# A change to a kernel

A Trainium2 kernel in raw Bass. Each change is traced through the code before it is run; then its result is given, and at the end why.

## The inputs

From the reference program:

~~~python
kernel_name = 'mk_adaln_ffn_d2_seqx_r8_380e8b'
~~~

The reference program's inputs, by name, type and shape:

~~~text
x: float32 [128, 32, 512]
cond_128: float32 [128, 128]
fside_S_0: float32 [32]
L0_cond_W0: float32 [128, 128]
L0_cond_b0: float32 [128]
L0_cond_W1: float32 [128, 128]
L0_cond_b1: float32 [128]
L0_cond_W2: float32 [128, 8]
L0_cond_b2: float32 [8]
L0_cond_weight: float32 [8, 32, 32, 1]
L0_cond_bias_k: float32 [8, 32]
L0_ffn_W_base: float32 [512, 512]
L0_ffn_b_base: float32 [512]
L0_ffn_lora_A: float32 [16, 8, 512]
L0_ffn_lora_B: float32 [16, 512, 8]
L0_ffn_router_W: float32 [16, 512]
L0_ffn_router_b: float32 [16]
L0_ffn_domain_prior: float32 [16]
L0_ffn_active: int32 [4]
L1_cond_weight: float32 [32, 8, 9]
L1_cond_c_weight: float32 [32, 128]
L1_ffn_base_W: float32 [512, 512]
L1_ffn_gate_W: float32 [28, 512]
L1_ffn_lora_A: float32 [28, 8, 512]
L1_ffn_lora_B: float32 [28, 512, 8]
~~~

## The kernel

This version passes the check below. Parts that the changes do not touch are left out, as marked.

~~~python
import numpy as np
import concourse.bass as bass
from concourse import mybir
from contextlib import ExitStack
P = 128
BATCH, CH, D = 128, 32, 512
BT = P // CH
NT = BATCH // BT
HC = D // P
NPH, NQ = 4, D // 4
GROUPS, GC, TAPS = 4, 8, 9
CG = BT * GROUPS
WIN = 12
KIM = WIN * GC
KC = KIM + BT
NQP = NQ + 2
E0, ACT0, R = 16, 4, 8
L0N = ACT0 * R
ZS = R + 1
Z0N = ACT0 * ZS
E1 = 28
L1N = E1 * R
H1N = L1N + E1
HB = L1N // 2
K1 = HB
K0 = 3 * L0N + 5
MK = 8
UA = 3
PHASED_OUT = True
SCALING = 2.0
EPS = 1e-12
UNROLL, LAG = 4, 2
C_COND, C_W0, C_W1, C_W2, C_B2, C_B0, C_B1, C_FS, C_CW = 0, 128, 256, 384, 392, 400, 401, 402, 434
C_END = C_CW + CH
class Tile:
    def __init__(self, i, c):
        self.i, self.c = i, c
    def __add__(self, n):
        return Tile(self.i, self.c + n)
    def n(self):
        return self.c if self.i is None else self.i * UNROLL + self.c
    def mod(self, m):
        return self.c % m
    def over(self, m):
        return self.c // m if self.i is None else self.i * (UNROLL // m) + self.c // m
    def count(self, of=1, part=1):
        return self.c * of + part if self.i is None else self.i * (UNROLL * of) + (self.c * of + part)
    def live(self):
        return self.i is not None or 0 <= self.c < NT
def steps(engine, step, first, last, loop_from, loops):
    for c in range(first, loop_from):
        step(Tile(None, c))
    with engine.Fori(0, loops) as i:
        for u in range(UNROLL):
            step(Tile(i, loop_from + u))
    for c in range(loop_from + loops * UNROLL, last + 1):
        step(Tile(None, c))
def build(nc, x, xt, pack, kw, rows_a, rows_b, router, active, b_base, w0, w1, a1, b1, wc, out):
    f32, f32r, i32, u32 = mybir.dt.float32, mybir.dt.float32r, mybir.dt.int32, mybir.dt.uint32
    ALU = mybir.AluOpType
    ACT = mybir.ActivationFunctionType
    X = mybir.AxisListType.X
    ctx = ExitStack()
    with ctx:
        def sb(name, shape, dt=f32):
            return ctx.enter_context(nc.sbuf_tensor(name, shape, dt))
        def pb(name, banks=1):
            return ctx.enter_context(nc.psum_tensor(name, [P, banks * 512], f32))
        def sem(name):
            return ctx.enter_context(nc.semaphore(name))
        scratch = nc.dram_tensor("x1_scratch", (NT, P, NPH, NQP), f32, kind="Internal").ap()
# ... lines 72 to 83 left out
        w1_hi = sb("w1_hi", [P, HC, D], f32r)
        w1_lo = sb("w1_lo", [P, HC, D], f32r)
# ... lines 86 to 89 left out
        b1_hi = sb("b1_hi", [K1, 2, D], f32r)
        b1_lo = sb("b1_lo", [K1, 2, D], f32r)
# ... lines 92 to 138 left out
        x1 = sb("x1", [P, 4, NPH, NQP])
        win = sb("win", [KC, 2, CG, NQ])
        c1 = sb("c1", [P, D])
        c1_hi = sb("c1_hi", [P, 2, NPH, P], f32r)
        c1_lo = sb("c1_lo", [P, 2, NPH, P], f32r)
# ... lines 144 to 156 left out
        g1t_hi = sb("g1t_hi", [K1, 2, P], f32r)
        g1t_lo = sb("g1t_lo", [K1, 2, P], f32r)
        y_sb = sb("y_sb", [P, 2, D])
        p_u, p_y0, p_chy, p_t = pb("p_u", 2), pb("p_y0", 2), pb("p_chy", 3), pb("p_t")
        p_cv, p_h1, p_y1 = p_chy[:, 0:512], p_chy[:, 512:1024], p_chy[:, 1024:1536]
# ... lines 162 to 164 left out
        NY = D // 2
        ZA, ZB, ZE = 512 - Z0N - NY, 512, 512 + NY
        HALVES = {"a": (slice(ZA, ZB), slice(0, Z0N + NY)), "b": (slice(ZB, ZE), slice(Z0N + NY, Z0N + D))}
# ... lines 168 to 177 left out
        y_stored = [sem(f"y_stored{n}") for n in range(2)]
# ... lines 179 to 214 left out
        g1_tr, g1t_hi_done, g1t_lo_done = sem("g1_tr"), sem("g1t_hi_done"), sem("g1t_lo_done")
        y1_mm, y_done = sem("y1_mm"), sem("y_done")
        x_v = x.rearrange("(t b) c h -> t (b c) h", b=BT)
        out_v = out.rearrange("(t b) c h -> t (b c) h", b=BT)
        windows = scratch.rearrange("t (a i) f q -> t (i f) a q", i=GC)
        block = ctx.enter_context(nc.Block())
        def is_last(tile):
            return tile.i is None and tile.c == NT - 1
        def at(tile, c):
            return tile.i is None and tile.c == c
        def y1_bank(tile):
            return p_u[:, 0:512] if is_last(tile) else p_y1
        def after(eng, semaphore, tile, ahead=0, of=1, part=1):
            t = tile + ahead
            if t.live():
                eng.wait_ge(semaphore, t.count(of, part))
        def after_dma(eng, semaphores, tile, ahead=0, count=16):
            t = tile + ahead
            if t.live():
                m = len(semaphores)
                eng.wait_ge(semaphores[t.mod(m)], (t.over(m) + 1) * count)
        p_mlp, p_vrow = p_y0[:, 512:512 + P], p_y0[:, 680:680 + ACT0]
        p_am, p_att, p_beta0 = p_t[:, 0:MK], p_t[0:MK, P:2 * P], p_t[:, 2 * P:2 * P + NT]
        p_beta1 = p_cv[:, 0:CH]
        p_rs0, p_rsw0 = p_cv[:, 0:Z0N], {"a": p_cv[:, Z0N:Z0N + NY], "b": p_t[:, 0:NY]}
        def by_phases(a):
            return a[:].rearrange("p (a r o) -> p a r o", r=NPH, o=GC)
        def by_group(a):
            return a.rearrange("p r (a o) -> p a r o", o=GC)
        def mix_blocks(tiles, n, b):
            rows = slice(b * CH, (b + 1) * CH)
            return (mix[rows, tiles, b * CH + n:(b + 1) * CH:BT],
                    p_mix[n * CH:(n + 1) * CH, :].rearrange("p (m t b) -> p t b m", b=BT, t=NT)[:, tiles, b])
        RAW = CH // BT * BATCH // 2
        def raw_blocks(n, b):
            rows = slice(b * CH, (b + 1) * CH)
            return (mix[rows, REST, b * CH + n:(b + 1) * CH:BT],
                    mix_raw[n * CH:(n + 1) * CH, :].rearrange("p (m t b) -> p t b m", b=BT, t=NT)[:, REST, b])
        def by_slot(z):
            return z.rearrange("p (s n) -> p s n", n=ZS)
        FIRST, REST = slice(0, UNROLL), slice(UNROLL, NT)
        W0_ORDER = (0, 2, 1, 3)
        MIX_FIRST, MIX_REST = BT * BT // 2, BT * BT
        @block.sync
        def _(sp):
            def load_w0(c):
                sp.dma_start(w_sb[:, c, :], w0[:, c * D:(c + 1) * D]).then_inc(ld_w0[c], 16)
            def load_xt(t):
                sp.dma_start(xt_sb[:, t % 4, :], xt[t]).then_inc(xt_loaded[t % 4], 16)
# ... lines 264 to 297 left out
            def load_x(s):
                after(sp, x1_done, s, -2)
                sp.dma_start(x_sb[:, (s + 2).mod(4), :], x_v[(s + 2).n()]).then_inc(x_loaded[(s + 2).mod(4)], 16)
            def load_next_xt(s):
                t = s + 5
                after(sp, xt_lo_done, t, -4)
                sp.dma_start(xt_sb[:, t.mod(4), :], xt[t.n()]).then_inc(xt_loaded[t.mod(4)], 16)
            def step(s):
                if (s + -1).live():
# ... lines 307 to 309 left out
                    for j in range(WIN // NPH):
                        rows = slice(j * NPH * GC, (j + 1) * NPH * GC)
                        sp.dma_start(win[rows, v.mod(2)], windows[v.n()][:, :, j:j + NQ]).then_inc(win_loaded[v.mod(2)], 16)
                if (s + 2).live():
                    load_x(s)
                if (s + 5).live():
                    load_next_xt(s)
                if (s + -3).live():
                    v = s + -3
                    after(sp, y_done, v)
                    sp.dma_start(out_v[v.n()], y_sb[:, v.mod(2), :]).then_inc(y_stored[v.mod(2)], 16)
                if s.live():
                    after(sp, x1_done, s)
                    sp.dma_start(scratch[s.n()], x1[:, s.mod(4)]).then_inc(x1_stored[s.mod(4)], 16)
            steps(sp, step, 0, NT + 2, 3, 6)
            for n in range(2):
                sp.wait_ge(y_stored[n], 16 * NT // 2)
        @block.gpsimd
        def _(pool):
            pool.memset(ident[:], 0.0).then_inc(zeroed_id, 1)
            pool.iota(iota_e_i[:], pattern=[[1, E1]], base=0, channel_multiplier=0).then_inc(iotas_done, 1)
            pool.wait_ge(zeroed_id, 1)
            pool.affine_select(out=ident[:], in_=ident[:], compare_op=ALU.not_equal, fill=1.0, base=0,
                               pattern=[[-1, P]], channel_multiplier=1).then_inc(ident_done, 1)
            pool.memset(kw_sb[:], 0.0).then_inc(kw_zeroed, 1)
            pool.memset(att_t[:], 0.0).then_inc(att_t_zeroed, 1)
# ... lines 336 to 344 left out
            for f in range(2):
                pool.memset(x1[:, :, :, f * (NQP - 1):f * (NQP - 1) + 1], 0.0).then_inc(x1_padded, 1)
            def zero_mix(groups):
                for n in groups:
                    pool.memset(mix[:, n * UNROLL:(n + 1) * UNROLL, :], 0.0).then_inc(mix_zeroed, 1)
# ... lines 350 to 356 left out
            pool.wait_ge(vlog_done, 1)
            pool.tensor_tensor(vall[:], prior_log[:], rt_sb[:, 0], ALU.add).then_inc(vall_done, 1)
            pool.wait_ge(vall_done, 1)
            for k in range(ACT0):
                pool.tensor_copy(vact[:, k:k + 1], vall[:, bass.ds(experts[k], 1)]).then_inc(vact_done, 1)
            zero_mix(range(3, NT // UNROLL))
            def z_row(t):
                after(pool, z0_done, t, -2)
                pool.tensor_tensor(z_add[:, t.mod(2)], rs0[:], beta0[:, t.n(), :].to_broadcast([P, Z0N]), ALU.mult).then_inc(z_mul_done, 1)
                after(pool, z_mul_done, t)
                logits = z_add[:, t.mod(2)].rearrange("p (s n) -> p s n", n=ZS)[:, :, R]
                pool.tensor_tensor(logits, logits, vrow[:], ALU.add).then_inc(z_add_done, 1)
                after(pool, z_add_done, t)
            def late_mix(blocks):
                for k in blocks:
                    pool.tensor_copy(*raw_blocks(k // BT, k % BT)).then_inc(mix_rest_done, 1)
                    pool.wait_ge(mix_rest_done, k + 1)
            pool.wait_ge(mix_zeroed, NT // UNROLL)
            pool.wait_ge(raw_act_done, 2)
            late_mix(range(0, 2))
# ... lines 377 to 380 left out
            def step(s):
# ... lines 382 to 396 left out
                if s.live():
# ... lines 398 to 401 left out
                    pool.tensor_copy(wc_sb[KIM:KC, s.mod(2)].rearrange("b g (r o) -> b g r o", r=NPH),
                                     beta1_rows[KIM:KC, s.n(), :].rearrange("b (g o) -> b g o", g=GROUPS).unsqueeze(2)
                                     .to_broadcast([BT, GROUPS, NPH, GC])).then_inc(wc_beta_done, 1)
            steps(pool, step, 0, NT + 1, 3, 6)
        @block.scalar
        def _(act):
            act.dma_start(rt_sb[:], router.rearrange("p (a e) -> p a e", a=2)).then_inc(ld_rt, 16)
            def xt_high(t):
                after_dma(act, xt_loaded, t)
                after(act, u_mm["a"], t, -2)
                after(act, u_mm["b"], t, -2)
                nc.scalar.copy(xt_hi[:, t.mod(2)], xt_sb[:, t.mod(4)]).then_inc(xt_hi_done, 1)
            def mix_high(t):
                if t.i is None and t.c in (0, UNROLL):
                    if t.c == 0:
                        act.wait_ge(mix_act_done, MIX_FIRST)
                        act.wait_ge(mix_dve_done, MIX_FIRST)
                    else:
                        act.wait_ge(mix_rest_done, MIX_REST)
                after(act, mixed_mm, t, -4)
                nc.scalar.copy(mix_hi[:, t.mod(4)], mix[:, t.n(), :]).then_inc(mixt_hi_done, 1)
            def u_high(t, half):
                banks, cols = HALVES[half]
                after(act, u_mm[half], t)
                after(act, mixed_mm, t, -4)
                nc.scalar.copy(u_hi[:, t.mod(4), cols], p_u[:, banks]).then_inc(u_hi_done[half], 1)
            def mix_copies(tiles, ns):
                for n in ns:
                    for b in range(BT):
                        nc.scalar.copy(*mix_blocks(tiles, n, b)).then_inc(mix_act_done, 1)
            def raw_copied(n):
                half = slice(n * RAW, (n + 1) * RAW)
                nc.scalar.copy(mix_raw[:, half], p_mix[:, half]).then_inc(raw_act_done, 1)
            def w0_high(c):
                act.wait_ge(ld_w0[c], 16)
                nc.scalar.copy(w0_hi[:, c, Z0N:Z0N + D], w_sb[:, c]).then_inc(w0_hi_act, 1)
# ... lines 438 to 459 left out
            act.wait_ge(rsw0_mm, 1)
            nc.scalar.copy(b0_raw[3 * L0N:3 * L0N + 3, NY:D], p_rsw0["b"][3 * L0N:3 * L0N + 3]).then_inc(rsw0b_done, 1)
            xt_high(third)
            act.wait_ge(ld_a1, 16)
            nc.scalar.copy(a1_hi[:], a1_sb[:]).then_inc(a1_hi_done, 1)
            u_high(second, "b")
            act.wait_ge(rs0_done, 1)
            nc.scalar.copy(b0_raw[3 * L0N:3 * L0N + 3, 0:NY], p_rsw0["a"][3 * L0N:3 * L0N + 3]).then_inc(rsw0_done, 1)
            def step(s):
                if (s + -3).live():
                    after(act, g1_tr, s, -3)
                    nc.scalar.copy(g1t_hi[:], p_g1t).then_inc(g1t_hi_done, 1)
                def c1_high(v):
                    after(act, c1_tr, v)
                    after(act, y1_mm, v, -2)
                    nc.scalar.copy(by_group(c1_hi[:, v.mod(2)]), by_phases(c1)).then_inc(c1_hi_done, 1)
                def z0_exponent(v):
                    after(act, z0_nmax_done, v)
                    nc.scalar.activation(z0_exp[:], by_slot(z0[:])[:, :, R], ACT.Exp, bias=z0_nmax[:],
                                         accum_out=z0_sum[:]).then_inc(z0_exp_done, 1)
                def g0t_copied(v):
                    after(act, g0_tr, v)
                    nc.scalar.copy(g0t[:], p_g0t).then_inc(g0t_done, 1)
                def t_exponent(v):
                    after(act, ntop_done, v)
                    nc.scalar.activation(t_exp[:], top[:, 0:2], ACT.Exp, bias=ntop[:],
                                         accum_out=t_sum[:]).then_inc(t_exp_done, 1)
                def w1_high(n):
                    half = slice(n * HC // 2, (n + 1) * HC // 2)
                    act.wait_ge(ld_w1, 16)
                    nc.scalar.copy(w1_hi[:, half], w_sb[:, half]).then_inc(w1_hi_done, 1)
                if at(s, 0):
                    z0_exponent(s)
# ... lines 493 to 506 left out
                elif at(s, 1):
                    u_high(s + 2, "b")
                    z0_exponent(s)
                    act.wait_ge(ld_b1, 16)
                    nc.scalar.copy(b1_hi[:], b1_sb[:]).then_inc(b1_hi_done, 1)
                    u_high(s + 2, "a")
                    w1_high(1)
# ... lines 514 to 518 left out
                elif at(s, 2):
# ... lines 520 to 525 left out
                    nc.scalar.copy(win[KIM:KC, 1].rearrange("k (b g) q -> k b (g q)", g=GROUPS),
                                   ident[KIM:KC, KIM:KC].unsqueeze(2).to_broadcast([BT, BT, GROUPS * NQ])).then_inc(batch_rows_done, 1)
                    t_exponent(s + -LAG)
                    g0t_copied(s)
                    act.wait_ge(mix_zeroed, NT // UNROLL)
                    mix_high(s + 2)
                else:
                    if (s + -LAG).live() and not is_last(s + -LAG):
                        c1_high(s + -LAG)
                    if s.live() and not is_last(s):
                        z0_exponent(s)
                    if (s + 2).live():
                        mix_high(s + 2)
                    if (s + 4).live():
                        xt_high(s + 4)
                    t = s + UA
                    if t.live():
                        u_high(t, "b")
                    if s.live():
                        g0t_copied(s)
                    if (s + -LAG).live():
                        t_exponent(s + -LAG)
                    if is_last(s + -1):
                        c1_high(s + -1)
                    if at(s, NT - 2):
                        z0_exponent(s + 1)
                    if t.live():
                        u_high(t, "a")
            steps(act, step, 0, NT + 2, 3, 6)
        @block.vector
        def _(dve):
            V = nc.vector
            V.memset(ones[:], 1.0).then_inc(ones_done, 1)
            dve.wait_ge(ones_done, 1)
            V.tensor_copy(ones_r[:], ones[:]).then_inc(ones_r_done, 1)
            V.memset(beta5[:, :, 3:5], 1.0).then_inc(beta5_ones, 1)
            dve.wait_ge(ld_rt, 16)
            V.tensor_scalar(prior[:], rt_sb[:, 1], EPS, None, ALU.add).then_inc(eps_done, 1)
            dve.wait_ge(ident_done, 1)
            V.tensor_copy(ident_r[:], ident[:]).then_inc(ident_r_done, 1)
            dve.wait_ge(iotas_done, 1)
            V.tensor_copy(iota_e[:], iota_e_i[:]).then_inc(iota_e_done, 1)
            V.tensor_copy(win[KIM:KC, 0].rearrange("k (b g) q -> k b (g q)", g=GROUPS),
                          ident[KIM:KC, KIM:KC].unsqueeze(2).to_broadcast([BT, BT, GROUPS * NQ])).then_inc(batch_rows_0, 1)
            def xt_low(t):
                after(dve, xt_hi_done, t)
                V.tensor_tensor(xt_lo[:, t.mod(2)], xt_sb[:, t.mod(4)], xt_hi[:, t.mod(2)].bitcast(f32),
                                ALU.subtract).then_inc(xt_lo_done, 1)
            first, second, third = (Tile(None, t) for t in range(3))
            def mix_low(t, wait=None):
                after(dve, mixt_hi_done, t)
                if wait is not None:
                    wait()
                V.tensor_tensor(mix_lo[:, t.mod(4)], mix[:, t.n(), :], mix_hi[:, t.mod(4)].bitcast(f32),
                                ALU.subtract).then_inc(mixt_lo_done, 1)
            def w0_high(c, n):
                dve.wait_ge(ld_w0[c], 16)
                V.tensor_copy(w0_hi[:, c, Z0N:Z0N + D], w_sb[:, c]).then_inc(w0_hi_dve, 1)
                dve.wait_ge(w0_hi_dve, n)
            def w0_low(c):
                V.tensor_tensor(w0_lo[:, c, Z0N:Z0N + D], w_sb[:, c], w0_hi[:, c, Z0N:Z0N + D].bitcast(f32),
                                ALU.subtract).then_inc(w0_lo_done, 1)
            def u_low(t, half):
                banks, cols = HALVES[half]
                after(dve, u_hi_done[half], t)
                V.tensor_tensor(u_lo[:, t.mod(4), cols], p_u[:, banks], u_hi[:, t.mod(4), cols].bitcast(f32),
                                ALU.subtract).then_inc(u_lo_done[half], 1)
            def mix_copies(tiles, ns):
                for n in ns:
                    for b in range(BT):
                        V.tensor_copy(*mix_blocks(tiles, n, b)).then_inc(mix_dve_done, 1)
            def a1_low(n):
                half = slice(n * HC // 2, (n + 1) * HC // 2)
                dve.wait_ge(a1_hi_done, 1)
                V.tensor_tensor(a1_lo[:, half], a1_sb[:, half], a1_hi[:, half].bitcast(f32), ALU.subtract).then_inc(a1_lo_done, 1)
            def b1_low(n):
                a, cols = n // 2, slice(n % 2 * NY, (n % 2 + 1) * NY)
                dve.wait_ge(b1_hi_done, 1)
                V.tensor_tensor(b1_lo[:, a, cols], b1_sb[:, a, cols], b1_hi[:, a, cols].bitcast(f32), ALU.subtract).then_inc(b1_lo_done, 1)
            def w1_low(n):
                half = slice(n * HC // 2, (n + 1) * HC // 2)
                dve.wait_ge(w1_hi_done, n + 1)
                V.tensor_tensor(w1_lo[:, half], w_sb[:, half], w1_hi[:, half].bitcast(f32),
                                ALU.subtract).then_inc(w1_lo_done, 1)
# ... lines 610 to 614 left out
            dve.wait_ge(am_mm, 1)
            V.tensor_tensor(am[:], p_am, pack_sb[:, C_B2:C_B2 + MK], ALU.add).then_inc(am_done, 1)
            dve.wait_ge(am_done, 1)
            V.tensor_reduce(am_max[:], am[:], X, ALU.max, negate=True).then_inc(am_max_done, 1)
            w0_high(2, 2)
            w0_low(2)
            xt_low(first)
            dve.wait_ge(beta1_mm, 1)
            V.tensor_tensor(beta1[:], p_beta1, pack_sb[:, C_FS:C_FS + CH], ALU.add).then_inc(beta1_done, 1)
            dve.wait_ge(am_exp_done, 1)
            V.reciprocal(am_rec[:], am_sum[:]).then_inc(am_rec_done, 1)
            dve.wait_ge(am_rec_done, 1)
            V.tensor_scalar(att[:], am_exp[:], am_rec[:], None, ALU.mult).then_inc(att_done, 1)
            dve.wait_ge(w0_hi_act, 1)
            w0_low(1)
# ... lines 630 to 654 left out
            dve.wait_ge(beta5_ones, 1)
            V.tensor_copy(beta5[:, :, 2], beta5[:, :, 0]).then_inc(beta5_done, 1)
            a1_low(0)
            u_low(second, "b")
            def step(s):
                def output(v):
                    after(dve, y1_mm, v)
                    after_dma(dve, y_stored, v, -2)
                    V.tensor_tensor(y_sb[:, v.mod(2), :].rearrange("p (f q) -> p f q", f=NPH),
                                    y1_bank(v).rearrange("p (f q) -> p f q", f=NPH), x1[:, v.mod(4), :, 1:1 + NQ],
                                    ALU.add).then_inc(y_done, 1)
                def residual(v):
                    after(dve, y0_mm, v)
                    after_dma(dve, x_loaded, v)
                    after_dma(dve, x1_stored, v, -4)
                    V.tensor_tensor(x1[:, v.mod(4), :, 1:1 + NQ], p_x1.rearrange("p (f q) -> p f q", q=NQ),
                                    x_sb[:, v.mod(4), :].rearrange("p (f q) -> p f q", f=NPH), ALU.add).then_inc(x1_done, 1)
                def c1_transposed(v):
                    after(dve, cv_mm, v)
                    after(dve, c1_hi_done, v, -1)
                    after(dve, c1_lo_done, v, -1)
                    V.transpose(c1[:], p_cv).then_inc(c1_tr, 1)
                def c1_low(v):
                    after(dve, c1_hi_done, v)
                    V.tensor_tensor(by_group(c1_lo[:, v.mod(2)]), by_phases(c1),
                                    by_group(c1_hi[:, v.mod(2)].bitcast(f32)), ALU.subtract).then_inc(c1_lo_done, 1)
                def g1t_low(v):
                    after(dve, g1t_hi_done, v)
                    V.tensor_tensor(g1t_lo[:], p_g1t, g1t_hi[:].bitcast(f32), ALU.subtract).then_inc(g1t_lo_done, 1)
                def z0_logits(v):
                    after(dve, z0_mm, v)
                    after(dve, z_add_done, v)
                    V.tensor_tensor(z0[:], p_z0, z_add[:, v.mod(2), :], ALU.add).then_inc(z0_done, 1)
                    after(dve, z0_done, v)
                    V.tensor_reduce(z0_nmax[:], by_slot(z0[:])[:, :, R], X, ALU.max, negate=True).then_inc(z0_nmax_done, 1)
                def g0_scaled(v):
                    after(dve, z0_exp_done, v)
                    V.reciprocal(z0_rec[:], z0_sum[:]).then_inc(z0_rec_done, 1)
                    after(dve, z0_rec_done, v)
                    V.tensor_scalar(alpha[:], z0_exp[:], z0_rec[:], SCALING, ALU.mult, ALU.mult).then_inc(alpha_done, 1)
                    after(dve, alpha_done, v)
                    V.tensor_tensor(g0[:].rearrange("p (s r) -> p s r", r=R), by_slot(z0[:])[:, :, 0:R],
                                    alpha[:].unsqueeze(2).to_broadcast([P, ACT0, R]), ALU.mult).then_inc(g0_done, 1)
                    after(dve, g0_done, v)
                    after(dve, g0_tr, v, -1)
                    V.tensor_copy(g0s[:, 0:3 * L0N].rearrange("p (a n) -> p a n", n=L0N)[:, 0:3:2, :],
                                  g0[:].unsqueeze(1).to_broadcast([P, 2, L0N])).then_inc(g0_hi_done, 1)
                    after(dve, g0_hi_done, v)
                    V.tensor_tensor(g0s[:, L0N:2 * L0N], g0[:], g0s[:, 0:L0N].bitcast(f32), ALU.subtract).then_inc(g0_lo_done, 1)
                ahead = at(s, NT - 2) or is_last(s)
                early = at(s, 0) or at(s, 1)
                if at(s, 0):
                    z0_logits(s)
                    xt_low(s + 2)
                    g0_scaled(s)
                    u_low(s + 1, "a")
                    dve.wait_ge(b0_round_done, 1)
                    dve.wait_ge(lomask_done, 1)
                    V.scalar_tensor_tensor(b0_stack[:], b0_round[:].bitcast(f32), minus_lo_row[0:K0], b0_raw[:],
                                           ALU.mult, ALU.add).then_inc(b0_done, 1)
                    mix_low(s + 1)
                    u_low(s + 2, "b")
# ... lines 717 to 733 left out
                elif at(s, 2):
# ... lines 735 to 739 left out
                    c1_low(s + -LAG)
                    z0_logits(s)
                    u_low(s + 3, "a")
                    g0_scaled(s)
                    mix_low(s + 1)
                else:
                    if (s + -LAG).live() and not is_last(s + -LAG):
                        c1_transposed(s + -LAG)
                    if (s + -3).live() and not is_last(s + -LAG):
                        g1t_low(s + -3)
                    if s.live() and not is_last(s):
                        z0_logits(s)
                    if (s + -LAG).live() and not is_last(s + -LAG):
                        c1_low(s + -LAG)
                    if s.live() and not is_last(s):
                        g0_scaled(s)
                if is_last(s):
                    residual(s)
                if (s + -3).live() and not is_last(s + -LAG):
                    output(s + -3)
                if at(s, NT - 2):
                    residual(s)
                if not early and not at(s, 2) and (s + 4).live():
                    xt_low(s + 4)
                if (s + -LAG).live():
                    v = s + -LAG
                    if at(v, 0):
                        dve.wait_ge(iota_e_done, 1)
                    after(dve, h1_mm, v)
                    V.tensor_copy(logits[:], p_h1[:, L1N:H1N]).then_inc(logits_done, 1)
                    if not at(s, 2) and (s + 2).live():
                        mix_low(s + 2, lambda: after(dve, logits_done, v))
                    else:
                        after(dve, logits_done, v)
                    V.max(top[:], logits[:]).then_inc(top_done, 1)
                    after(dve, top_done, v)
                    V.tensor_scalar(ntop[:], top[:, 0:1], -1.0, None, ALU.mult).then_inc(ntop_done, 1)
                    V.max_index(top_i[:], top[:], logits[:]).then_inc(top_i_done, 1)
                    after(dve, top_i_done, v)
                    V.tensor_copy(top_f[:], top_i[:, 0:2]).then_inc(top_f_done, 1)
                    if at(s, 2):
                        b1_low(3)
                    if is_last(v + 1):
                        c1_transposed(v + 1)
                    if is_last(v):
                        g1t_low(s + -3)
                    after(dve, t_exp_done, v)
                    V.reciprocal(t_rec[:], t_sum[:]).then_inc(t_rec_done, 1)
                    after(dve, t_rec_done, v)
                    V.tensor_scalar(prob[:], t_exp[:], t_rec[:], SCALING, ALU.mult, ALU.mult).then_inc(prob_done, 1)
                    after(dve, prob_done, v)
                    after(dve, top_f_done, v)
                    V.tensor_scalar(gate_a[:], iota_e[:], top_f[:, 0:1], prob[:, 0:1], ALU.is_equal, ALU.mult).then_inc(gate_a_done, 1)
                    V.tensor_scalar(gate_b[:], iota_e[:], top_f[:, 1:2], prob[:, 1:2], ALU.is_equal, ALU.mult).then_inc(gate_b_done, 1)
                    after(dve, gate_a_done, v)
                    after(dve, gate_b_done, v)
                    V.tensor_tensor(gate[:], gate_a[:], gate_b[:], ALU.add).then_inc(gate_done, 1)
                    after(dve, gate_done, v)
                    after(dve, g1_tr, v, -1)
                    V.tensor_tensor(g1[:].rearrange("p a (e r) -> p a e r", r=R),
                                    p_h1[:, 0:L1N].rearrange("p (a e r) -> p a e r", a=2, r=R),
                                    gate[:].rearrange("p (a e) -> p a e", a=2).unsqueeze(3).to_broadcast([P, 2, E1 // 2, R]),
                                    ALU.mult).then_inc(g1_done, 1)
                    if is_last(v + 1):
                        c1_low(v + 1)
                if is_last(s + -LAG):
                    output(s + -3)
                if at(s, NT - 2):
                    z0_logits(s + 1)
                    g0_scaled(s + 1)
                if not early and not at(s, 2) and (s + UA).live():
                    u_low(s + UA, "b")
                    u_low(s + UA, "a")
                if not early and not ahead and s.live():
                    residual(s)
                if at(s, 2):
                    xt_low(s + 4)
                    mix_low(s + 2)
            dve.wait_ge(x1_padded, 2)
            steps(dve, step, 0, NT + 2, 3, 6)
        @block.tensor
        def _(pe):
            mm = nc.tensor.matmul
            def hi_passes(psum, operands, start):
                for n, (lhs_hi, _, rhs_hi, rhs_lo) in enumerate(operands):
                    mm(psum, lhs_hi, rhs_hi, start=start and n == 0, stop=False)
                    mm(psum, lhs_hi, rhs_lo, start=False, stop=False)
            def lo_passes(psum, operands, stop):
                for n, (_, lhs_lo, rhs_hi, _) in enumerate(operands):
                    last = mm(psum, lhs_lo, rhs_hi, start=False, stop=stop and n == len(operands) - 1)
                return last
            def column_sums(psum, rows, hi, lo):
                for c in range(HC):
                    mm(psum, ones_r[:, 0:rows], hi[:, c], start=c == 0, stop=False)
                    last = mm(psum, ones_r[:, 0:rows], lo[:, c], start=False, stop=c == HC - 1)
                return last
            def u_operands(t, cols):
                slot = t.mod(2)
                return [(xt_hi[:, slot, c * P:(c + 1) * P], xt_lo[:, slot, c * P:(c + 1) * P], w0_hi[:, c, cols], w0_lo[:, c, cols])
                        for c in range(HC)]
            def u_half(t, half):
                banks, cols = HALVES[half]
                after(pe, xt_hi_done, t)
                after(pe, u_lo_done[half], t, -1)
                hi_passes(p_u[:, banks], u_operands(t, cols), True)
                after(pe, xt_lo_done, t)
                lo_passes(p_u[:, banks], u_operands(t, cols), True).then_inc(u_mm[half], 1)
            pe.wait_ge(ones_done, 1)
            def keep_busy(n):
                for _ in range(n):
                    mm(p_u[:, 0:P], ones[:], ones[:], start=True, stop=True)
            keep_busy(6)
            pe.wait_ge(ld_pack, 16)
            cond = pack_sb[:, C_COND:C_COND + BATCH]
            mm(p_mlp, pack_sb[:, C_W0:C_W0 + P], cond, start=True, stop=True).then_inc(u1_mm, 1)
            by_batch = [slice(b * CH, (b + 1) * CH) for b in range(BT)]
            mm(p_beta1, cond, pack_sb[:, C_CW:C_CW + CH], start=True, stop=True).then_inc(beta1_mm, 1)
            keep_busy(1)
            pe.wait_ge(m1_done, 1)
            mm(p_mlp, pack_sb[:, C_W1:C_W1 + P], m1[:], start=True, stop=True).then_inc(u2_mm, 1)
            keep_busy(2)
            pe.wait_ge(m2_done, 1)
            mm(p_am, m2[:], pack_sb[:, C_W2:C_W2 + MK], start=True, stop=True).then_inc(am_mm, 1)
            first = Tile(None, 0)
            banks, cols = HALVES["b"]
            def first_chunk(n):
                c = W0_ORDER[n]
                pe.wait_ge(w0_lo_done, n + 1)
                hi_passes(p_u[:, banks], u_operands(first, cols)[c:c + 1], n == 0)
# ... lines 869 to 880 left out
            for b in range(BT):
                last = mm(p_beta0[by_batch[b]], kw_sb[0:MK, CH * CH:CH * CH + CH],
                          att_t[0:MK].rearrange("k (t b) -> k b t", b=BT)[:, b, :], start=True, stop=True)
            last.then_inc(beta0_mm, 1)
            for m in range(CH // BT):
                last = mm(p_mix[:, m * BATCH:(m + 1) * BATCH], kw_sb[:, m * BT * CH:(m + 1) * BT * CH], att_t[:],
                          start=True, stop=True)
            last.then_inc(mix_mm, 1)
            first_chunk(3)
            after(pe, xt_lo_done, first)
            lo_passes(p_u[:, banks], u_operands(first, cols), True).then_inc(u_mm["b"], 1)
            pe.wait_ge(beta0_done, 1)
            pe.wait_ge(ones_r_done, 1)
            column_sums(p_rsw0["b"], P, w0_hi[:, :, cols], w0_lo[:, :, cols]).then_inc(rsw0_mm, 1)
            pe.wait_ge(a0_lo_done, 1)
            u_half(first, "a")
            pe.wait_ge(vact_done, ACT0)
            mm(p_vrow, ones[0:1, :], vact[:], start=True, stop=True).then_inc(vrow_mm, 1)
            pe.wait_ge(beta1_done, 1)
            _, cols = HALVES["a"]
            column_sums(p_cv[:, 0:Z0N + NY], P, w0_hi[:, :, cols], w0_lo[:, :, cols]).then_inc(zrow_mm, 1)
            u_half(Tile(None, 1), "b")
            def step(s):
                def mixing(v):
                    slot = v.mod(4)
                    if at(v, 0):
                        pe.wait_ge(vrow_done, 1)
                    after(pe, u_lo_done["a"], v)
                    after(pe, u_lo_done["b"], v)
                    after(pe, mixt_lo_done, v)
                    after(pe, x1_done, v, -1)
                    for half in "ab":
                        banks, cols = HALVES[half]
                        ops = [(mix_hi[:, slot], mix_lo[:, slot], u_hi[:, slot, cols], u_lo[:, slot, cols])]
                        hi_passes(p_y0[:, banks], ops, True)
                        lo_passes(p_y0[:, banks], ops, half == "a").then_inc(z0_mm if half == "a" else mixed_mm, 1)
                def transpose_g0(v):
                    after(pe, g0_lo_done, v)
                    after(pe, g0_beta_done, v)
                    if at(v, 0):
                        pe.wait_ge(beta0_done, 1)
                        pe.wait_ge(ident_r_done, 1)
                    mm(p_g0t, g0s[:], ident_r[:], start=True, stop=True).then_inc(g0_tr, 1)
                def low_rank_0(v):
                    after(pe, g0t_done, v)
                    if at(v, 0):
                        pe.wait_ge(b0_done, 1)
                    mm(p_y0[:, ZA + Z0N:ZB], g0t[:], b0_stack[:, 0:NY], start=False, stop=True, skip_group_check=True)
                    mm(p_y0[:, ZB:ZE], g0t[:], b0_stack[:, NY:D], start=False, stop=True).then_inc(y0_mm, 1)
                def conv(v):
                    after_dma(pe, win_loaded, v, 0, 16 * (WIN // NPH))
                    after(pe, c1_tr, v, -1)
                    after(pe, wc_beta_done, v)
                    if at(v, 0):
                        pe.wait_ge(ld_wc, 32)
                        pe.wait_ge(batch_rows_0, 1)
                        pe.wait_ge(rsw0_done, 1)
                    if at(v, 1):
                        pe.wait_ge(batch_rows_done, 1)
                    for g in range(GROUPS):
                        for j in range(P // CH):
                            rows = slice(j * CH, (j + 1) * CH)
                            last = mm(p_cv[rows, :].rearrange("p (b g m) -> p b g m", b=BT, g=GROUPS)[:, :, g], wc_sb[:, v.mod(2), g, :],
                                      win[:, v.mod(2)].rearrange("p (b g) q -> p b g q", g=GROUPS)[:, :, g, rows],
                                      start=True, stop=True)
                    last.then_inc(cv_mm, 1)
                def transpose_g1(v):
                    after(pe, g1_done, v)
                    after(pe, g1t_lo_done, v, -1)
                    if at(v, 0):
                        pe.wait_ge(rsw0b_done, 1)
                    for a in range(2):
                        last = nc.tensor.transpose(p_g1t[:, a, :], g1[:, a, :], ident[:])
                    last.then_inc(g1_tr, 1)
                def low_rank_1(v, between=lambda: None):
                    ranks = [(g1t_hi[:, a, :], g1t_lo[:, a, :], b1_hi[:, a, :], b1_lo[:, a, :]) for a in range(2)]
                    after(pe, g1t_hi_done, v)
                    hi_passes(y1_bank(v), ranks, False)
                    after(pe, g1t_lo_done, v)
                    between()
                    lo_passes(y1_bank(v), ranks, True).then_inc(y1_mm, 1)
                def lows_1(v):
                    lows = [(c1_hi[:, v.mod(2), c, :], c1_lo[:, v.mod(2), c, :], a1_hi[:, c, :], a1_lo[:, c, :]) for c in range(HC)]
                    after(pe, c1_hi_done, v)
                    after(pe, g1_done, v, -1)
                    if at(v, 0):
                        pe.wait_ge(a1_lo_done, 2)
                        pe.wait_ge(mix_act_done, MIX_FIRST)
                        pe.wait_ge(mix_dve_done, MIX_FIRST)
                        pe.wait_ge(raw_act_done, 2)
                    hi_passes(p_h1[:, 0:H1N], lows, True)
                    after(pe, c1_lo_done, v)
                    lo_passes(p_h1[:, 0:H1N], lows, True).then_inc(h1_mm, 1)
                def base_1(v, between=lambda: None):
                    full = [(c1_hi[:, v.mod(2), c, :], c1_lo[:, v.mod(2), c, :], w1_hi[:, c, :], w1_lo[:, c, :]) for c in range(HC)]
                    if at(v, 0):
                        pe.wait_ge(w1_lo_done, 2)
                    elif not is_last(v):
                        after(pe, y_done, v, -1)
                    hi_passes(y1_bank(v), full, True)
                    between()
                    lo_passes(y1_bank(v), full, False)
                if at(s, NT - 3):
                    mixing(s)
                    low_rank_1(s + -3)
                    lows_1(s + -LAG)
                    transpose_g0(s)
                    base_1(s + -LAG, lambda: low_rank_0(s))
                    conv(s + -1)
                    mixing(s + 1)
                    transpose_g1(s + -LAG)
                elif at(s, NT - 2):
                    low_rank_1(s + -3)
                    transpose_g0(s)
                    lows_1(s + -LAG)
                    low_rank_0(s)
                    base_1(s + -LAG, lambda: mixing(s + 1))
                    conv(s + -1)
                    transpose_g1(s + -LAG)
                elif is_last(s):
                    low_rank_1(s + -3, lambda: transpose_g0(s))
                    low_rank_0(s)
                    lows_1(s + -LAG)
                    base_1(s + -LAG)
                    conv(s + -1)
                    transpose_g1(s + -LAG)
                elif is_last(s + -1):
                    low_rank_1(s + -3)
                    lows_1(s + -LAG)
                    conv(s + -1)
                    base_1(s + -LAG)
                    lows_1(s + -1)
                    transpose_g1(s + -LAG)
                elif is_last(s + -LAG):
                    base_1(s + -LAG, lambda: low_rank_1(s + -3))
                    transpose_g1(s + -LAG)
                    low_rank_1(s + -LAG)
                elif at(s, 0):
                    mixing(s)
                    u_half(s + 1, "a")
                    u_half(s + 2, "b")
                    transpose_g0(s)
                    u_half(s + 2, "a")
                    low_rank_0(s)
                elif at(s, 1):
                    u_half(s + 2, "b")
                    mixing(s)
# ... lines 1028 to 1059 left out
def by_phase(a):
    return np.ascontiguousarray(a.reshape(*a.shape[:-1], NQ, NPH).swapaxes(-1, -2)).reshape(a.shape)
# ... lines 1062 to 1097 left out
def kernel(**inputs):
    import concourse.bacc as bacc
    from concourse.bass_utils import run_bass_kernel_spmd
    arrays = lay_out({k: np.asarray(v) for k, v in inputs.items()})
    nc = bacc.Bacc("TRN2", target_bir_lowering=False, num_devices=1)
    args = {n: nc.dram_tensor(f"in_{n}", a.shape, mybir.dt.from_np(a.dtype), kind="ExternalInput").ap()
            for n, a in arrays.items()}
    out = nc.dram_tensor("out", (BATCH, CH, D), mybir.dt.float32, kind="ExternalOutput").ap()
    build(nc, out=out, **args)
    r = run_bass_kernel_spmd(nc, [{f"in_{n}": a for n, a in arrays.items()}], core_ids=[0])
    phased = r.results[0]["out"].reshape(BATCH, CH, NPH, NQ)
    return np.ascontiguousarray(phased.swapaxes(-1, -2)).reshape(BATCH, CH, D)
~~~

## The check

Each version is built for the chip and then run in the instruction-level simulator with its race detector on. The run must end, and the outputs must be finite and agree with the reference within bounds. A version can fail by a data race, a semaphore race, a deadlock, NaN or inf, wrong values, a read of memory that it has not written, or a refusal by the build. The simulator fills memory that was never written with NaN and refuses most reads of bytes that still belong to an earlier tile.

## Change 1, to the kernel above

~~~diff
--- before.py
+++ after.py
@@ -317,13 +317,19 @@
                 if (s + -3).live():
                     v = s + -3
                     after(sp, y_done, v)
-                    sp.dma_start(out_v[v.n()], y_sb[:, v.mod(2), :]).then_inc(y_stored[v.mod(2)], 16)
+                    if is_last(v):
+                        halves = out_v[v.n()].rearrange("p (n d) -> p n d", n=2)
+                        sp.dma_start(halves[:, 0], y_sb[:, v.mod(2), 0:NY]).then_inc(y_stored[v.mod(2)], 16)
+                        sp.wait_ge(y_done, NT + 1)
+                        sp.dma_start(halves[:, 1], y_sb[:, v.mod(2), NY:D]).then_inc(y_stored[v.mod(2)], 16)
+                    else:
+                        sp.dma_start(out_v[v.n()], y_sb[:, v.mod(2), :]).then_inc(y_stored[v.mod(2)], 16)
                 if s.live():
                     after(sp, x1_done, s)
                     sp.dma_start(scratch[s.n()], x1[:, s.mod(4)]).then_inc(x1_stored[s.mod(4)], 16)
             steps(sp, step, 0, NT + 2, 3, 6)
             for n in range(2):
-                sp.wait_ge(y_stored[n], 16 * NT // 2)
+                sp.wait_ge(y_stored[n], 16 * (NT // 2 + n))
         @block.gpsimd
         def _(pool):
             pool.memset(ident[:], 0.0).then_inc(zeroed_id, 1)
@@ -532,7 +538,7 @@
                 else:
                     if (s + -LAG).live() and not is_last(s + -LAG):
                         c1_high(s + -LAG)
-                    if s.live() and not is_last(s):
+                    if s.live():
                         z0_exponent(s)
                     if (s + 2).live():
                         mix_high(s + 2)
@@ -547,8 +553,6 @@
                         t_exponent(s + -LAG)
                     if is_last(s + -1):
                         c1_high(s + -1)
-                    if at(s, NT - 2):
-                        z0_exponent(s + 1)
                     if t.live():
                         u_high(t, "a")
             steps(act, step, 0, NT + 2, 3, 6)
@@ -663,6 +667,15 @@
                     V.tensor_tensor(y_sb[:, v.mod(2), :].rearrange("p (f q) -> p f q", f=NPH),
                                     y1_bank(v).rearrange("p (f q) -> p f q", f=NPH), x1[:, v.mod(4), :, 1:1 + NQ],
                                     ALU.add).then_inc(y_done, 1)
+                def last_output(n):
+                    v = Tile(None, NT - 1)
+                    dve.wait_ge(y1_mm, NT + n)
+                    if n == 0:
+                        after_dma(dve, y_stored, v, -2)
+                    cols, phases = slice(n * NY, (n + 1) * NY), slice(n * NPH // 2, (n + 1) * NPH // 2)
+                    V.tensor_tensor(y_sb[:, v.mod(2), cols].rearrange("p (f q) -> p f q", q=NQ),
+                                    y1_bank(v)[:, cols].rearrange("p (f q) -> p f q", q=NQ), x1[:, v.mod(4), phases, 1:1 + NQ],
+                                    ALU.add).then_inc(y_done, 1)
                 def residual(v):
                     after(dve, y0_mm, v)
                     after_dma(dve, x_loaded, v)
@@ -701,7 +714,7 @@
                                   g0[:].unsqueeze(1).to_broadcast([P, 2, L0N])).then_inc(g0_hi_done, 1)
                     after(dve, g0_hi_done, v)
                     V.tensor_tensor(g0s[:, L0N:2 * L0N], g0[:], g0s[:, 0:L0N].bitcast(f32), ALU.subtract).then_inc(g0_lo_done, 1)
-                ahead = at(s, NT - 2) or is_last(s)
+                ending = at(s, NT - 3) or at(s, NT - 2) or is_last(s)
                 early = at(s, 0) or at(s, 1)
                 if at(s, 0):
                     z0_logits(s)
@@ -747,18 +760,17 @@
                         c1_transposed(s + -LAG)
                     if (s + -3).live() and not is_last(s + -LAG):
                         g1t_low(s + -3)
-                    if s.live() and not is_last(s):
+                    if s.live():
                         z0_logits(s)
                     if (s + -LAG).live() and not is_last(s + -LAG):
                         c1_low(s + -LAG)
-                    if s.live() and not is_last(s):
+                    if s.live():
                         g0_scaled(s)
-                if is_last(s):
-                    residual(s)
-                if (s + -3).live() and not is_last(s + -LAG):
+                if is_last(s + -3):
+                    for n in range(2):
+                        last_output(n)
+                elif (s + -3).live() and not is_last(s + -LAG):
                     output(s + -3)
-                if at(s, NT - 2):
-                    residual(s)
                 if not early and not at(s, 2) and (s + 4).live():
                     xt_low(s + 4)
                 if (s + -LAG).live():
@@ -779,8 +791,6 @@
                     V.tensor_copy(top_f[:], top_i[:, 0:2]).then_inc(top_f_done, 1)
                     if at(s, 2):
                         b1_low(3)
-                    if is_last(v + 1):
-                        c1_transposed(v + 1)
                     if is_last(v):
                         g1t_low(s + -3)
                     after(dve, t_exp_done, v)
@@ -791,6 +801,10 @@
                     after(dve, top_f_done, v)
                     V.tensor_scalar(gate_a[:], iota_e[:], top_f[:, 0:1], prob[:, 0:1], ALU.is_equal, ALU.mult).then_inc(gate_a_done, 1)
                     V.tensor_scalar(gate_b[:], iota_e[:], top_f[:, 1:2], prob[:, 1:2], ALU.is_equal, ALU.mult).then_inc(gate_b_done, 1)
+                    if ending:
+                        residual(s)
+                    if is_last(v + 1):
+                        c1_transposed(v + 1)
                     after(dve, gate_a_done, v)
                     after(dve, gate_b_done, v)
                     V.tensor_tensor(gate[:], gate_a[:], gate_b[:], ALU.add).then_inc(gate_done, 1)
@@ -804,13 +818,10 @@
                         c1_low(v + 1)
                 if is_last(s + -LAG):
                     output(s + -3)
-                if at(s, NT - 2):
-                    z0_logits(s + 1)
-                    g0_scaled(s + 1)
                 if not early and not at(s, 2) and (s + UA).live():
                     u_low(s + UA, "b")
                     u_low(s + UA, "a")
-                if not early and not ahead and s.live():
+                if not early and not ending and s.live():
                     residual(s)
                 if at(s, 2):
                     xt_low(s + 4)
@@ -820,13 +831,13 @@
         @block.tensor
         def _(pe):
             mm = nc.tensor.matmul
-            def hi_passes(psum, operands, start):
+            def hi_passes(psum, operands, start, part=False):
                 for n, (lhs_hi, _, rhs_hi, rhs_lo) in enumerate(operands):
-                    mm(psum, lhs_hi, rhs_hi, start=start and n == 0, stop=False)
-                    mm(psum, lhs_hi, rhs_lo, start=False, stop=False)
-            def lo_passes(psum, operands, stop):
+                    mm(psum, lhs_hi, rhs_hi, start=start and n == 0, stop=False, skip_group_check=part)
+                    mm(psum, lhs_hi, rhs_lo, start=False, stop=False, skip_group_check=part)
+            def lo_passes(psum, operands, stop, part=False):
                 for n, (_, lhs_lo, rhs_hi, _) in enumerate(operands):
-                    last = mm(psum, lhs_lo, rhs_hi, start=False, stop=stop and n == len(operands) - 1)
+                    last = mm(psum, lhs_lo, rhs_hi, start=False, stop=stop and n == len(operands) - 1, skip_group_check=part)
                 return last
             def column_sums(psum, rows, hi, lo):
                 for c in range(HC):
@@ -959,6 +970,14 @@
                     after(pe, g1t_lo_done, v)
                     between()
                     lo_passes(y1_bank(v), ranks, True).then_inc(y1_mm, 1)
+                def low_rank_1_halves(v):
+                    after(pe, g1t_hi_done, v)
+                    after(pe, g1t_lo_done, v)
+                    for n in range(2):
+                        cols = slice(n * NY, (n + 1) * NY)
+                        ranks = [(g1t_hi[:, a, :], g1t_lo[:, a, :], b1_hi[:, a, cols], b1_lo[:, a, cols]) for a in range(2)]
+                        hi_passes(y1_bank(v)[:, cols], ranks, False, True)
+                        lo_passes(y1_bank(v)[:, cols], ranks, True, True).then_inc(y1_mm, 1)
                 def lows_1(v):
                     lows = [(c1_hi[:, v.mod(2), c, :], c1_lo[:, v.mod(2), c, :], a1_hi[:, c, :], a1_lo[:, c, :]) for c in range(HC)]
                     after(pe, c1_hi_done, v)
@@ -979,42 +998,37 @@
                         after(pe, y_done, v, -1)
                     hi_passes(y1_bank(v), full, True)
                     between()
-                    lo_passes(y1_bank(v), full, False)
-                if at(s, NT - 3):
+                    lo_passes(y1_bank(v), full, is_last(v))
+                if at(s, NT - 3) or at(s, NT - 2):
                     mixing(s)
                     low_rank_1(s + -3)
                     lows_1(s + -LAG)
                     transpose_g0(s)
                     base_1(s + -LAG, lambda: low_rank_0(s))
                     conv(s + -1)
-                    mixing(s + 1)
-                    transpose_g1(s + -LAG)
-                elif at(s, NT - 2):
-                    low_rank_1(s + -3)
-                    transpose_g0(s)
-                    lows_1(s + -LAG)
-                    low_rank_0(s)
-                    base_1(s + -LAG, lambda: mixing(s + 1))
-                    conv(s + -1)
                     transpose_g1(s + -LAG)
                 elif is_last(s):
-                    low_rank_1(s + -3, lambda: transpose_g0(s))
-                    low_rank_0(s)
+                    mixing(s)
+                    low_rank_1(s + -3)
                     lows_1(s + -LAG)
-                    base_1(s + -LAG)
-                    conv(s + -1)
+                    transpose_g0(s)
+                    def first_layer_ends():
+                        low_rank_0(s)
+                        conv(s + -1)
+                    base_1(s + -LAG, first_layer_ends)
                     transpose_g1(s + -LAG)
                 elif is_last(s + -1):
                     low_rank_1(s + -3)
                     lows_1(s + -LAG)
-                    conv(s + -1)
-                    base_1(s + -LAG)
+                    base_1(s + -LAG, lambda: conv(s + -1))
+                    transpose_g1(s + -LAG)
                     lows_1(s + -1)
-                    transpose_g1(s + -LAG)
                 elif is_last(s + -LAG):
-                    base_1(s + -LAG, lambda: low_rank_1(s + -3))
-                    transpose_g1(s + -LAG)
-                    low_rank_1(s + -LAG)
+                    def gates_end():
+                        low_rank_1(s + -3)
+                        transpose_g1(s + -LAG)
+                    base_1(s + -LAG, gates_end)
+                    low_rank_1_halves(s + -LAG)
                 elif at(s, 0):
                     mixing(s)
                     u_half(s + 1, "a")
~~~

### Trace

1. Hunks in order (NT = 32, NY = 256, last tile 31).
- sp: the store of tile 31 is split into two DMAs on `y_stored[1]`, with `y_done` waited at 32 and 33.
- sp: the final wait becomes `16 * (NT // 2 + n)`.
- act: `z0_exponent(31)` moves from step 30 to step 31.
- dve: new `last_output(n)`, touching `y1_mm`, `y_stored`, `y_done`, `p_u[:, 0:512]`, `y_sb`, `x1`.
- dve: `ahead` becomes `ending` (steps 29 to 31); `z0_logits(31)` and `g0_scaled(31)` move to step 31; `residual(s)` and `c1_transposed(31)` move behind `gate_b`.
- pe: `part` passes `skip_group_check`; new `low_rank_1_halves`; `base_1` sets `stop` on the last tile; steps 29 to 33 are reordered.

2. Store counts. Slot 0 takes 16 DMAs, total 256. Slot 1 takes tiles 1 to 29 (15 DMAs) plus two halves, 17 × 16 = 272. The waits are 16 × 16 = 256 and 16 × 17 = 272; both match. `y_done` reaches 31 after `output(30)`, then 32 and 33 from the halves; sp waits `after(sp, y_done, v)` = 32 and `NT + 1` = 33. Both half DMAs share `y_stored[1]`. Can an ambiguous value be waited on? `last_output(0)` waits for tile 29, (14 + 1) × 16 = 240, before its `y_done` increment releases either half. The only later wait is the full 272. No intermediate value is used.

3. The loop covers steps 3 to 26, so steps 27 to 34 are static and `at` and `is_last` see them. `ending` holds at s = 29, 30, 31, where `(s + -LAG).live()` is true, so each `residual(s)` is issued once, and `not ending` drops the later copy.

4. Deadlock, step 29 (30 has the same shape).
- pe `mixing(29)` needs `x1_done` of 28, from dve step 28. `lows_1(27)` needs `c1_high(27)` and `c1_low(27)`, both early in their steps.
- `transpose_g0(29)` needs `g0_scaled(29)`, which needs `z0_exponent(29)`; act issues it after `c1_high(27)`.
- `base_1(27)` needs `y_done` of 26; `output(26)` follows `g0_scaled` and needs only `low_rank_1(26)`.
- `low_rank_0(29)` needs `g0t_copied(29)`, which act issues before `t_exponent(27)`. dve waits on `t_exp_done`, then `residual(29)` waits on `y0_mm`, which needs nothing later from dve.
- `conv(28)` needs the windows of 28, stored from `x1` at sp step 28. `transpose_g1(27)` needs `g1_done`, after `residual(29)`.
The waits between sp's window loads are left out. On the printed lines no cycle forms.

5. Step 31. `mixing(31)` needs `x1_done` of 30, from dve step 30. act runs `c1_high(29)`, `z0_exponent(31)`, `g0t_copied(31)`, `t_exponent(29)`. dve runs `z0_logits(31)`, `c1_low(29)`, `g0_scaled(31)`, `output(28)`, then `residual(31)` after `low_rank_0(31)`. `conv(30)` needs `c1_tr` of 29, from the start of the step. The pool's `z_row` schedule is left out; tile 31 now asks for it later than before. The step ends.

6. Step 32. pe: `low_rank_1(29)`, `lows_1(30)`, `base_1(30)` waits `y_done` of 29, `conv(31)`, `transpose_g1(30)`, `lows_1(31)`. dve issues `output(29)` before the gate block, then `c1_transposed(31)` waits `cv_mm` of 31, and then `g1_done` of 30 follows. `conv(31)` precedes `transpose_g1(30)`, so that chain resolves. `c1_high(31)` follows `t_exponent(30)` and needs `c1_tr` of 31 and `y1_mm` of 29; `c1_low(31)` follows; `lows_1(31)` waits on `c1_high(31)` and on `g1_done` of 30 before it rewrites `p_h1`, and on `c1_low(31)` before its `lo_passes`. All waits can be met.

7. Step 33. `base_1(31)` starts a group on `p_u[:, 0:512]`; `c1_hi` and `c1_lo` of 31 were waited for in `lows_1(31)`. The last reader of that bank, `u_low(31, "a")` at step 28, was waited for in `mixing(31)`. `low_rank_1(30)` needs `g1t_low(30)`, which dve issues under `is_last(v)` after the logits copy, and raises `y1_mm` to 31. `transpose_g1(31)` waits `g1t_lo_done` of 30 and `g1_done` of 31. act copies `g1t_hi` for tile 31 at step 34, after `g1_tr`. dve step 34 has `is_last(s + -LAG)` false for s − 2 = 32, so `g1t_low(31)` runs there before `last_output`. The halves receive both operands.

8. Accumulation in the halves. `base_1(31)` has `start=True` on its first matmul over all 512 columns and 128 partitions. The Trainium skill, "PSUM — Partial Sum Buffer", states that a matmul without the first flag adds where the bit is set and that the last flag changes nothing on hardware. The start on `p_y1` and the transposes into `p_g1t` in between address other tensors. Each half adds onto the base sum, output [128, 256], right operands `b1_hi[:, a, cols]` of shape [112, 256]. The values come out as before.

9. `y1_mm` counts. Half 0 gives 32, half 1 gives 33. `last_output(0)` waits `NT + 0` = 32 and `last_output(1)` waits 33. act's `c1_high` waits at most for 30. The counts agree.

10. Does `last_output(0)` read a bank that the tensor engine is still writing? `y1_bank(31)` is `p_u[:, 0:512]`; `pb` allots `banks * 512` fp32 columns, so this slice is one 2 KiB bank. Half 0 is columns 0:256, half 1 is columns 256:512 of that same bank, both on all 128 partitions.
- pe, n = 0: four `hi_passes` matmuls and two `lo_passes` matmuls, the last with `.then_inc(y1_mm, 1)`, value 32.
- pe, n = 1: six matmuls into `y1_bank(v)[:, cols]`, with no wait in front; both `after` lines stand before the loop.
- dve: `dve.wait_ge(y1_mm, NT + n)` passes at 32, the store wait at 240 concerns tile 29, and the `tensor_tensor` reads `y1_bank(v)[:, 0:256]`.
No semaphore links that read to the six matmuls of half 1 in either direction. The Trainium skill, "PSUM — Partial Sum Buffer", states that two engines on one bank and quadrant collide even at disjoint columns, and that guards go by bank. The vector read and the tensor writes are an unordered pair on one bank: a PSUM bank conflict.

11. Does the `u_half` pattern show such a pair being accepted? `HALVES` gives "a" columns 220:512 and "b" columns 512:768, which lie in different banks. It offers no cover for step 10.

12. Remaining places. `last_output(1)` writes `y_sb[:, 1, 256:512]` while the first half DMA reads columns 0:256: disjoint SBUF bytes. `x1[:, 3, phases, 1:129]` of tile 31 was written by `residual(31)`, and `conv(31)` depends on it through the store. Moving `mixing(30)` to step 30 keeps its wait on `x1_done` of 29, which guards `p_y0`. `z0_logits(31)` rewrites `z0` after `g0_scaled(30)` waited on `z0_exp_done` and `g0_done`.

13. Weighing. Counts, waits and sums close, and no deadlock appears in steps 29 to 34. One fault stands: the read of columns 0:256 in `last_output(0)` is unordered against half 1's matmuls in the same bank, on every schedule, at the final tile. The forecast is a data race, reported as a PSUM bank conflict on `p_u`.

Verdict before the run: it fails with a data race (chance of passing: 10 in 100).

### Result

The version failed with a data race.

~~~text
PsumBankConflict: PSUM bank conflict (core 0): DVE READ(p_u) and the earlier PE WRITE(p_u) both use PSUM bank 0, partitions 0-31, and nothing orders them: the earlier instruction is PE instruction #2654 and engine DVE is only synchronized with PE instructions through #2648.
Prior Instruction I-3466 :  PE Matmult out=[dt.float32@p_u_set+256:[[1024, 128], [1, 256]]] in=[dt.float32r@b1_hi_set+768:[[1024, 112], [1, 256]], dt.float32r@g1t_lo_set+128:[[256, 112], [1, 128]]] start_tensor_calc=False stop_tensor_calc=True tile_size=(128, 128) tile_position=(0, 0)  update:S[y1_mm]++1
Current Instruction I-2077 : DVE TensorTensor wait:S[y_stored1]>=240 out=[dt.float32@y_sb_set+512:[[1024, 128], [1, 256]]] in=[dt.float32@p_u_set:[[1024, 128], [1, 256]], dt.float32@x1_set+1561:[[2080, 128], [130, 2], [1, 128]]] op=AluOpType.add  update:S[y_done]++1
~~~

## Trying a fix

Step 10 found this fault: PE #2654 is half 1's last matmul (`p_u_set+256`), DVE's tracked #2648 is half 0's end, and I-2077 is `last_output(0)`. Half 1 must wait for that read; `y_done` at `NT` signals it and keeps both halves and the early store.

~~~diff
--- before.py
+++ after.py
@@ -977,4 +977,6 @@
                         cols = slice(n * NY, (n + 1) * NY)
                         ranks = [(g1t_hi[:, a, :], g1t_lo[:, a, :], b1_hi[:, a, cols], b1_lo[:, a, cols]) for a in range(2)]
+                        if n == 1:
+                            pe.wait_ge(y_done, NT)
                         hi_passes(y1_bank(v)[:, cols], ranks, False, True)
                         lo_passes(y1_bank(v)[:, cols], ranks, True, True).then_inc(y1_mm, 1)
~~~

`output(30)` brings `y_done` to 31 and `last_output(0)` to 32, so half 1 starts only after the bank has been read. That read needs `y1_mm` at 32, from half 0, and tile 29's store, so no cycle forms. The increment to 33 needs half 1 and thus follows the new wait. What remains is a fault in the reordered last steps or the left-out lines that this conflict hid; that seems the smaller weight. Chance of passing: 87 in 100.

The patched version passed the check.

The run confirms the cause: with `pe.wait_ge(y_done, NT)` before half 1, the check passes; the patched version was not run on a chip. The wait cures the fault and keeps both halves and the early store. It gives up the overlap of half 1's matmuls with the read of half 0. To keep that overlap, `y1_bank`, `base_1`, `low_rank_1_halves` and `last_output` would have to give each half its own bank.

## Why change 1 failed

The deciding rule, from the Trainium skill, "PSUM — Partial Sum Buffer": two engines must not use one bank and quadrant unordered, even at disjoint columns. Before the change, `output(31)` read tile 31's bank only after the group's last matmul, and no later matmul wrote that bank.

On a chip (not run), that page says overlapping accesses raise `PSUM_COLLISION` and readers mostly get wrong data.

The trace in hindsight. The trace reached the real cause, and step 10 decided it. Two details are false, and neither bears on the verdict. Step 8 places a start on `p_y1` between the first matmul of `base_1(31)` and the halves, but the matmuls on `p_y1` there are those of `low_rank_1(30)`, all with `start=False`; that group was started by `base_1(30)` at step 32. Step 4 says that `output(26)` needs only `low_rank_1(26)`, but it also waits on `y_stored` for tile 24. Steps 4 and 5 rested partly on left-out lines (sp's window waits, the pool's `z_row` schedule), and step 8 on the placement of `p_g1t`, whose definition is left out. The patched version keeps the reordered steps and passed, which settles the deadlock doubts for the simulator.

To carry over. When a matmul result is split into column pieces so that another engine reads one piece early, compute the bank and quadrants of each piece: where the pieces share a bank and a quadrant, every write there by a different engine from the reader must be ordered before the read or after it, or each piece needs a bank of its own.
